# A change to a kernel

A Trainium2 kernel in Tile. Each change is traced through the code before it is run; then its result is given, and at the end why.

## The inputs

The reference program's inputs, by name, type and shape:

~~~text
x: float32 [64, 32, 256]
ctx_512: float32 [64, 257, 64]
L0_xattn_Wq: float32 [256, 256]
L0_xattn_Wkv_expand: float32 [512, 64]
L0_xattn_Wout: float32 [256, 256]
L0_attn_g_norm: float32 [256]
L0_attn_Wq: float32 [256, 2048]
L0_attn_Wkv: float32 [256, 256]
L0_attn_Wout: float32 [2048, 256]
L0_attn_g_out: float32 [256]
L0_ffn_Wr: float32 [16, 256]
L0_ffn_br: float32 [16]
L0_ffn_W1: float32 [1024, 256]
L0_ffn_W2: float32 [256, 1024]
L1_xattn_Wq: float32 [2048, 256]
L1_xattn_w_kc_q: float32 [16, 128, 192]
L1_xattn_w_kc_kv: float32 [16, 128, 64]
L1_xattn_W_qr: float32 [16, 192, 64]
L1_xattn_W_kr: float32 [16, 64, 64]
L1_xattn_Wo: float32 [256, 2048]
L1_attn_Wq: float32 [16, 256, 16]
L1_attn_bq: float32 [16, 16]
L1_attn_Wk: float32 [4, 256, 16]
L1_attn_bk: float32 [4, 16]
L1_attn_Wv: float32 [4, 256, 16]
L1_attn_bv: float32 [4, 16]
L1_ffn_router_w: float32 [256, 8]
L1_ffn_gate_w: float32 [8, 256, 512]
L1_ffn_up_w: float32 [8, 256, 512]
L1_ffn_down_w: float32 [8, 512, 256]
~~~

## The kernel

This version passes the check below. Parts that the changes do not touch are left out, as marked.

~~~python
from contextlib import ExitStack
import concourse.bass as bass
import concourse.tile as tile
from concourse import mybir
from concourse._compat import with_exitstack
F32 = mybir.dt.float32
AF = mybir.ActivationFunctionType
ALU = mybir.AluOpType
AX = mybir.AxisListType
PSUM = bass.MemoryType.PSUM
P = 128
B, S, D = 64, 32, 256
NT = B * S // P
NG = NT // 4
KC = D // P
NKV, DC = 257, 64
NH = 16
# ... lines 18 to 20 left out
DP = D + 4
# ... lines 22 to 27 left out
V_GOUT, V_BR, V_BV, V_GN, V_BQ, V_BK = 0, 256, 272, 336, 338, 340
V_N = 342
def bc(ap, axis, n):
    shape = list(ap.shape)
    shape.insert(axis, n)
    return ap.unsqueeze(axis).to_broadcast(shape)
@with_exitstack
def perceiver_kernel(ctx: ExitStack, tc: tile.TileContext, a: dict, out: bass.AP):
    nc = tc.nc
    const = ctx.enter_context(tc.tile_pool(name="const", bufs=1))
    xtp = ctx.enter_context(tc.tile_pool(name="xtp", bufs=2))
    xnp = ctx.enter_context(tc.tile_pool(name="xnp", bufs=4))
# ... lines 40 to 49 left out
        return pool.tile(shape, F32, name=name)
    def sm(name, shape):
        return small.tile(shape, F32, tag=name.split("_")[0], name=name)
    cst = const.tile([P, C_N], F32, name="cst")
    xf = [const.tile([P, DP], F32, tag=f"x{t}", name=f"x{t}") for t in range(NT)]
    xs = [x[:, :D] for x in xf]
# ... lines 56 to 67 left out
    for o in range(KC):
        nc.sync.dma_start(
            a_kv[0:DC, o * P : (o + 1) * P].rearrange("p (r z) -> p r z", r=4),
# ... lines 71 to 74 left out
    def load_ctxa(g):
        src_ = a["ctxa"].rearrange("d (t c) -> d t c", c=P)[:, 4 * g : 4 * g + 4, :]
        nc.sync.dma_start(ctxa[0:DC, 4 * g : 4 * g + 4, :], src_)
        nc.sync.dma_start(ctxa[DC:P, 4 * g : 4 * g + 4, 0:64], src_[:, :, 64:P])
# ... lines 79 to 81 left out
    vec = const.tile([P, V_N], F32, name="vec")
    nc.sync.dma_start(vec, a["vecs"])
    for t in range(4, NT):
        nc.sync.dma_start(xs[t], a["x"][t * P : (t + 1) * P, :])
    for g in range(1, NG):
# ... lines 87 to 91 left out
    m4 = cst[:, C_M4 : C_M4 + 4]
    caus = cst[:, C_CAUS : C_CAUS + S]
    desc = cst[:, C_DESC : C_DESC + 16]
    pad = const.tile([P, DP], F32, name="pad")
    nc.vector.memset(pad, 0.0)
    nc.vector.memset(pad[:, D : D + 1], 2.0 * B * S)
    srt = dram.tile([NR, DP], F32, name="srt")
# ... lines 99 to 106 left out
    def rstd_of(mv, n, name, power=False):
        if power:
            rs = sm(f"lnr_{name}", [P, n])
            nc.gpsimd.tensor_scalar(rs, mv[:, :, 1], EPS, None, ALU.add)
            nc.gpsimd.tensor_tensor(rs, rs, mhalf[:, 0:n], ALU.pow)
            return rs
        ve = sm(f"lnv_{name}", [P, n])
        nc.vector.tensor_scalar_add(ve, mv[:, :, 1], EPS)
        sd = sm(f"lns_{name}", [P, n])
        nc.scalar.activation(sd, ve, AF.Sqrt)
        rs = sm(f"lnr_{name}", [P, n])
        nc.vector.reciprocal(rs, sd)
        return rs
    def stats(mv_slot, src, name):
# ... lines 121 to 159 stand in the diff
            tp = ps.tile([P, 512], F32, tag="mm", name=f"tp_{name}{g}_{k}")
            for i in range(4):
                nc.tensor.transpose(
                    tp[:, i * P : (i + 1) * P], xn[i][:, k * P : (k + 1) * P], ident
                )
            if gain is None:
                nc.scalar.copy(xT[:, k, :], tp)
            else:
                nc.scalar.activation(xT[:, k, :], tp, AF.Copy, scale=gain[:, k : k + 1])
        return xT
    def transposed_part(xn, xT, ps, k, name):
        tp = ps.tile([P, 512], F32, tag="mm", name=f"tp_{name}_{k}")
        for i in range(4):
            nc.tensor.transpose(tp[:, i * P : (i + 1) * P], xn[i][:, k * P : (k + 1) * P], ident)
        nc.scalar.copy(xT[:, k, :], tp)
    def softmax_rows(s_ps, t, work, name):
        s = work.tile([P, NH, S], F32, tag="s", name=f"s_{name}{t}")
        nc.vector.scalar_tensor_tensor(
            s.rearrange("p (r h) k -> p r (h k)", r=4),
            s_ps[:, :, :P],
            0.25,
            bc(caus4, 1, 4),
            ALU.mult,
            ALU.add,
        )
# ... lines 185 to 196 stand in the diff
        for c in range(4):
            nc.tensor.transpose(pt[:, c * P : (c + 1) * P], sf[:, c * P : (c + 1) * P], ident)
        pT = work.tile([P, 4, P], F32, tag="pT", name=f"pT_{name}{t}")
        nc.scalar.copy(pT.rearrange("p c q -> p (c q)"), pt)
        return pT
    mask2 = const.tile([P, 2], F32, name="mask2")
    nc.vector.tensor_reduce(
        mask2, m8.rearrange("p (r w) -> p w r", r=4), AX.X, ALU.add
    )
    caus4 = const.tile([P, P], F32, name="caus4")
    nc.vector.tensor_copy(caus4.rearrange("p (h k) -> p h k", h=4), bc(caus, 1, 4))
    def by_pairs(dst, src_):
        for k in range(KC):
            for o in range(KC):
                nc.sync.dma_start(
# ... lines 212 to 219 stand in the diff
                    rs = slice(32 * r, 32 * r + 32)
# ... lines 221 to 227 stand in the diff
                    )
        return s_ps
    gn = vec[:, V_GN : V_GN + KC]
    latT = {}
    keys = {}
    mbw = ExitStack()
    mbp = mbw.enter_context(tc.tile_pool(name="mbp", bufs=8))
    wb0 = ExitStack()
    kvp = wb0.enter_context(tc.tile_pool(name="wB0", bufs=2))
    def keys_norm(g):
        latT[g] = ln_group(g, "b", twice=True, act=True, power=g == 0)
    def keys_turn(g, ps):
        latT[g] = transposed(latT[g], ps, g, "b", gain=gn)
    def keys_of(g, ps, part):
        xT = latT[g]
        if part == 0:
            keys[g] = kvp.tile([P, 4, D], F32, tag="kv", name=f"kvb{g}"), sm(f"ssk_b{g}", [P, 4])
        kv, ssk = keys[g]
        for i in range(2 * part, 2 * part + 2):
            kv_ps = ps.tile([P, D], F32, tag="mm", name=f"kvp{g}_{i}")
# ... lines 248 to 255 left out
            nc.scalar.copy(kv[:, i, :], kv_ps)
            junk = kvp.tile([P, P], F32, tag="junk", name=f"junkb{g}_{i}")
            nc.scalar.activation(junk, kv[:, i, :P], AF.Square, accum_out=ssk[:, i : i + 1])
        if part == 1:
            sk = sm(f"sk_b{g}", [P, 4])
            nc.scalar.activation(sk, ssk, AF.Sqrt, bias=keps, scale=1.0 / 16.0)
            rk = sm(f"rk_b{g}", [P, 4])
            nc.vector.reciprocal(rk, sk)
# ... lines 264 to 266 left out
    def turn_keys(g, ps):
        kv = keys[g]
        kT_ps = ps.tile([P, 512], F32, tag="mm", name=f"kTp{g}")
        for i in range(4):
            nc.tensor.transpose(kT_ps[:, i * P : (i + 1) * P], kv[:, i, :P], ident)
        kT = kvp.tile([P, 512], F32, tag="kT", name=f"kTb{g}")
        nc.vector.tensor_copy(kT, kT_ps)
        keys[g] = kT, kv
    with tc.tile_pool(name="wA", bufs=2) as work, tc.tile_pool(
# ... lines 276 to 282 stand in the diff
        nc.sync.dma_start(b_kv, a["b_wkv"].rearrange("(k p) o -> p k o", p=P))
        b_o = weight(wabp, "b_o", [P, NH, D])
        nc.sync.dma_start(b_o, a["b_wo"].rearrange("(h p) o -> p h o", p=P))
        c_1 = weight(wcp, "c_1", [P, KC, 1024])
        nc.sync.dma_start(c_1, a["c_w1T"].rearrange("(k p) o -> p k o", p=P))
# ... lines 288 to 291 left out
        feats, sc, vals, turned, ctxo = {}, {}, {}, {}, {}
        def group(g, part):
            if g >= NG:
                return
            if g not in feats:
                qT = work.tile([P, KC, 512], F32, tag="qT", name=f"qTa{g}")
# ... lines 298 to 304 stand in the diff
                if part == 1:
                    q_ps = ps2.tile([P, 512], F32, tag="mm", name=f"qa{g}_{o}")
                    for k in range(KC):
                        nc.tensor.matmul(
                            q_ps, a_q[:, k, osl], xT[:, k, :], start=(k == 0), stop=(k == KC - 1)
                        )
                    nc.scalar.copy(qT[:, o, :], q_ps)
                if part == 2:
                    k_ps = ps2.tile([P, 512], F32, tag="mm", name=f"ka{g}_{o}")
                    nc.tensor.matmul(
                        k_ps,
                        a_kv[0:DC, osl],
                        ctxa[0:DC, 4 * g : 4 * g + 4, :],
# ... lines 318 to 320 left out
                    for w in range(2):
                        nc.scalar.activation(
                            kd[:, o, :, w, :],
                            k_ps.rearrange("p (b k) -> p b k", b=16),
                            AF.Copy,
                            scale=mask2[:, w : w + 1],
                        )
# ... lines 328 to 336 stand in the diff
            v_ps = [ps2.tile([P, 512], F32, tag="mm", name=f"va{t}_{z}") for z in range(2)]
            for jj in range(2):
                for z in range(2):
                    zs = slice(64 * z, 64 * z + 64)
                    for r in range(4):
                        nc.tensor.matmul(
                            v_ps[z][32 * r : 32 * r + 32, jj * D : (jj + 1) * D],
                            ctxa[zs, t, jj * S : (jj + 1) * S],
                            a_kv[zs, D : 2 * D],
                            start=True,
                            stop=True,
                            tile_position=(64 * z, 32 * r),
                        )
            for z in range(2):
                for jj in range(2):
                    nc.vector.tensor_tensor(
                        vd[:, 2 * z + jj],
                        v_ps[z][:, jj * D : (jj + 1) * D].rearrange(
                            "p (c h d) -> p c h d", c=4, h=4
                        ),
                        bc(bc(m4, 2, 16), 1, 4),
                        ALU.mult,
                    )
        def gather(t):
            pT, vd = turned.pop(t), vals.pop(t)
            o_ps = ps1.tile([P, KC, P], F32, tag="o", name=f"oa{t}")
            for j in range(4):
                for c in range(4):
                    p0 = 64 * (c % 2)
                    nc.tensor.matmul(
                        o_ps[p0 : p0 + 64, c // 2, j * S : (j + 1) * S],
                        vd[:, j, c].rearrange("p h d -> p (h d)"),
                        pT[:, c, j * S : (j + 1) * S],
                        start=True,
                        stop=True,
                    )
            oT = ctxo[t] = work.tile([P, KC, P], F32, tag="oT", name=f"oTa{t}")
            nc.scalar.copy(oT, o_ps)
        def project(t):
            oT = ctxo.pop(t)
            y_ps = ps1.tile([P, D], F32, tag="o", name=f"ya{t}")
            for k in range(KC):
                nc.tensor.matmul(
                    y_ps, oT[:, k, :], a_o[:, k, :], start=(k == 0), stop=(k == KC - 1)
                )
            nc.vector.tensor_add(xs[t], xs[t], y_ps)
# ... lines 383 to 392 stand in the diff
            12: [lambda: keys_of(0, ps2, 0)],
            13: [lambda: keys_of(0, ps2, 1)],
            15: [lambda: turn_keys(0, ps2)],
        }
        for t in range(NT + 2):
            if t + 1 < NT:
                score(t + 1)
            if t > 1:
                project(t - 2)
# ... lines 402 to 411 stand in the diff
    maskd = [dram.tile([16, 512], F32, name=f"maskd{g}") for g in range(NG)]
    choice = {}
    def choose_norm(g, act=True):
        choice[g] = ln_group(g, "r", act=act)
    def choose_turn(g, ps, work):
        xn = choice[g]
        xT = choice[g] = work.tile([P, KC, 512], F32, tag="xTr", name=f"xTr{g}", bufs=1)
        for k in range(KC):
            tp = ps.tile([P, 512], F32, tag="mm", name=f"tpr{g}_{k}")
            for i in range(4):
                nc.tensor.transpose(
                    tp[:, i * P : (i + 1) * P], xn[i][:, k * P : (k + 1) * P], ident
                )
            nc.scalar.copy(xT[:, k, :], tp)
        return xT
    def choose_blocks(g, ps, work):
        xT = choice[g]
        lg = work.tile([P, 4, 16], F32, tag="lg", name=f"lgc{g}", bufs=1)
        l_ps = ps.tile([P, 4, 16], F32, tag="mm", name=f"lpc{g}")
# ... lines 431 to 439 left out
        nc.vector.tensor_tensor(lg, l_ps, bc(vec[:, V_BR : V_BR + 16], 1, 4), ALU.add)
        mx = sm(f"mxc_{g}", [P, 4])
        nc.vector.tensor_reduce(mx, lg, AX.X, ALU.max)
        nc.vector.tensor_tensor(lg, lg, bc(mx, 2, 16), ALU.subtract)
        nc.scalar.activation(lg, lg, AF.Exp)
        su = sm(f"suc_{g}", [P, 4])
        nc.vector.tensor_reduce(su, lg, AX.X, ALU.add)
        ri = sm(f"ric_{g}", [P, 4])
        nc.vector.reciprocal(ri, su)
        nc.vector.tensor_tensor(lg, lg, bc(ri, 2, 16), ALU.mult)
        mask = work.tile([P, 4, 16], F32, tag="mask", name=f"maskc{g}", bufs=1)
        choice[g] = lg, mx, mask
    def choose_best(g, work, rounds):
        lg, mx, mask = choice[g]
        for r in rounds:
            nc.vector.tensor_reduce(mx, lg, AX.X, ALU.max)
            eq = work.tile([P, 4, 16], F32, tag="eq", name=f"eqc{g}_{r}", bufs=1)
            nc.vector.tensor_tensor(eq, lg, bc(mx, 2, 16), ALU.is_equal)
            nc.vector.tensor_tensor(eq, eq, bc(desc, 1, 4), ALU.mult)
            m2 = sm(f"m2c_{g}_{r}", [P, 4])
            nc.vector.tensor_reduce(m2, eq, AX.X, ALU.max)
# ... lines 461 to 470 left out
        mT_ps = ps.tile([16, 512], F32, tag="mm", name=f"mTp{g}")
# ... lines 472 to 476 left out
    def spread_to(mb, g, f):
        src = maskd[g].rearrange("(f z) t -> z f t", z=2)
# ... lines 479 to 524 left out
    def fetch(t, work):
        ct = work.tile([P, 2, NKV], F32, tag="rct", name=f"rct{t}", bufs=1)
        rt = work.tile([P, 2, NKV], F32, tag="rrt", name=f"rrt{t}", bufs=1)
        for z in range(2):
            src = a["ctxT"][:, 4 * t + 2 * z : 4 * t + 2 * z + 2, :]
# ... lines 530 to 553 left out
    with tc.tile_pool(name="wB", bufs=2) as work, tc.tile_pool(
        name="psB", bufs=1, space=PSUM
    ) as ps1, tc.tile_pool(name="psB2", bufs=2, space=PSUM) as ps2, tc.manual_schedule(
        engines={
# ... lines 558 to 562 left out
    ):
# ... lines 564 to 585 left out
        def query_part(n_):
# ... lines 587 to 590 left out
                queries[pair] = work.tile([P, NH, 256], F32, tag="qT", name=f"qTb{pair}")
            qT = queries[pair]
            xT = latT[pair // 2]
            c0 = 256 * (pair % 2)
            q_ps = ps2.tile([P, 2, 256], F32, tag="mm", name=f"qb{pair}_{h2}")
# ... lines 596 to 616 left out
        def similar(t):
            g, i = divmod(t, 4)
            kT = keys[g][0]
            qT, q2 = queries[t // 2], squares.pop(t)
            s_ps = ps1.tile([P, 512], F32, tag="S", name=f"Sb{t}")
# ... lines 622 to 642 left out
        def scale(t):
            s_ps, rq = sims[t]
            nc.vector.reciprocal(rq, rq)
            pT = sims[t] = work.tile([P, 512], F32, tag="pT", name=f"pTb{t}")
            nc.vector.tensor_tensor(pT, s_ps, rq, ALU.mult)
        def power(t):
            nc.scalar.activation(sims[t], sims[t], AF.Exp)
        def share(t):
            pT = sims[t]
            den = ps1.tile([P, 512], F32, tag="W", name=f"denb{t}", bufs=4)
            nc.tensor.matmul(den, blk, pT, start=True, stop=True)
            rd = work.tile([P, 512], F32, tag="rq", name=f"rdb{t}")
            nc.vector.reciprocal(rd, den)
            nc.vector.tensor_tensor(pT, pT, rd, ALU.mult)
        def gather(t):
            g, i = divmod(t, 4)
            kv, pT = keys[g][1], sims.pop(t)
            oT = ctxo[t] = work.tile([P, NH, P], F32, tag="oT", name=f"oTb{t}", bufs=1)
            av = [ps1.tile([P, 512], F32, tag="W", name=f"avb{t}_{j}", bufs=4) for j in range(4)]
            for j in range(4):
                jsl = slice(j * S, (j + 1) * S)
                nc.tensor.matmul(av[j], kv[jsl, i, P:], pT[jsl, :], start=True, stop=True)
            for j in range(4):
                jsl = slice(j * S, (j + 1) * S)
                avr = av[j].rearrange("p (h q) -> p h q", h=NH)
                if j % 2 == 0:
                    nc.vector.tensor_copy(oT[:, :, jsl], avr)
                else:
                    nc.scalar.copy(oT[:, :, jsl], avr)
# ... lines 672 to 678 left out
        def norm_stats(t):
            mv = sm(f"lnm_bo{t}", [P, 1, 2])
            stats(mv[:, 0, :], outs[t], f"bo{t}")
            ve = sm(f"lnv_bo{t}", [P, 1])
# ... lines 683 to 686 left out
        def norm_out(t):
            y_ps, mv, sd = outs.pop(t)
            rs = sm(f"lnr_bo{t}", [P, 1])
# ... lines 690 to 697 left out
        for n_ in range(AHEAD):
# ... lines 699 to 701 left out
        steps = {}
# ... lines 703 to 731 left out
        def spread(g):
            mb = []
            for f in range(8):
                mb.append(mbp.tile([P, 512], F32, tag="mb", name=f"mb{g}_{f}"))
# ... lines 736 to 795 left out
    with tc.tile_pool(name="wC", bufs=2) as work, tc.tile_pool(
        name="psC", bufs=2, space=PSUM
    ) as ps2, tc.manual_schedule(
        engines={mybir.EngineType.PE, mybir.EngineType.Activation}
    ):
# ... lines 801 to 920 left out
        xT = xT_c1
        rot0 = d_context(
            0, w1.tile([P, 4, NKV], F32, name="ct_d0"), w1.tile([P, 4, 2, DC], F32, name="na_d0")
        )
        for g in range(1, NG):
            hs = []
            for f in range(8):
                hs.append(work.tile([P, 512], F32, tag="h", name=f"hc{g}_{f}", bufs=9))
                hidden(g, f, xT, mb[f], hs[f], ps2, "h")()
            if g == 1:
                mb = spread(2)
                xn = ln_group(2, "c", power=True)
# ... lines 933 to 935 left out
            if g == 3:
                xn = ln_group(0, "d", power=True)
# ... lines 938 to 943 left out
            for i in range(4):
                output(g, hs, i, ps2, "y")
                if (g, i) == (1, 1):
                    xT = transposed(xn, ps2, 2, "c")
# ... lines 948 to 952 left out
                if g == 3 and i == 0:
                    latT[0] = transposed(xn, ps2, 0, "d")
# ... lines 955 to 964 left out
    with mbw, wd1:
# ... lines 966 to 968 left out
        with tc.tile_pool(name="wD", bufs=2) as work, tc.tile_pool(
            name="psD", bufs=1, space=PSUM
        ) as ps1, tc.tile_pool(
            name="psD2", bufs=2, space=PSUM
        ) as ps2, tc.manual_schedule(engines={mybir.EngineType.PE}):
# ... lines 974 to 987 stand in the diff
                        q_ps,
                        (e_q if part == 1 else e_k)[:, k, o * P : (o + 1) * P],
                        xT[:, k, :],
                        start=(k == 0),
                        stop=(k == KC - 1),
                    )
                if part == 1:
                    nc.scalar.activation(
                        qT[:, o, :], q_ps, AF.Identity, bias=e_b[:, 0, o : o + 1]
                    )
                else:
                    for w in range(2):
                        nc.scalar.activation(
                            kd[:, o, :, w, :],
                            q_ps.rearrange("p (b k) -> p b k", b=16),
                            AF.Identity,
                            scale=mask2[:, w : w + 1],
                            bias=e_bk[:, o, w : w + 1],
# ... lines 1006 to 1017 left out
            nc.vector.tensor_reduce(of4, ident.rearrange("p (z k) -> p z k", k=4), AX.X, ALU.add)
            nc.vector.tensor_reduce(
                maskj, of4.rearrange("p (r j) -> p j r", r=4)[:, 0:4], AX.X, ALU.add
# ... lines 1021 to 1025 left out
            def last_part(t, o_ps):
                for r in range(4):
                    rs = slice(32 * r, 32 * r + 32)
                    nc.tensor.matmul(
                        o_ps[rs, 1, 0:S],
                        plast[t % 3][rs, :],
                        ident[rs, rs],
# ... lines 1033 to 1049 left out
                    queries[gh] = work.tile([P, 8, 8, S], F32, tag="qT", name=f"qTd{gh}")
                d_queries(gh, r2, ps1, "mm")
            def score(b):
                ct = rot[b // 4][0]
                qT = queries[b // 8]
                probs[b] = pb = work.tile([P, 2, 2, NKV], F32, tag="pp", name=f"pp{b}", bufs=3)
                for u in range(2):
                    s_ps = ps2.tile([P, 2, 512], F32, tag="S", name=f"Sd{b}_{u}")
# ... lines 1058 to 1070 left out
                    for hh in range(2):
                        nc.scalar.activation(
# ... lines 1073 to 1075 left out
                            bias=nm[:, hh : hh + 1],
# ... lines 1077 to 1088 left out
            def turn(b):
                pT = work.tile([P, 2, 512], F32, tag="pT", name=f"pTd{b}")
                for c in range(2):
# ... lines 1092 to 1101 left out
                    else:
                        nc.vector.tensor_copy(pT[:, c, :], pt)
                o_ps = ps1.tile([P, 2, 256], F32, tag="o", name=f"od{b}")
                if b % 4 == 0 and b > 0:
                    last_part(b // 4 - 1, o_ps)
                del probs[b]
                probsT[b] = pT, o_ps
            def gather(b):
                t, j = divmod(b, 4)
                if j == 0:
                    ctxo[t] = work.tile([P, 8, P], F32, tag="co", name=f"co{t}")
                na, (pT, o_ps) = rot[t][1], probsT.pop(b)
                for c in range(2):
                    for hh in range(2):
                        nc.tensor.matmul(
                            o_ps[64 * hh : 64 * hh + 64, 0, :],
                            na[:, j, c, :],
                            pT[:, c, hh * 256 : (hh + 1) * 256],
                            start=(c == 0),
                            stop=(c == 1),
                        )
                nc.vector.tensor_copy(
                    ctxo[t][:, :, j * S : (j + 1) * S],
                    o_ps[:, 0, :].rearrange("p (r q) -> p r q", r=8),
                )
            def project(t):
                co = ctxo.pop(t)
                y_ps = ps1.tile([P, D], F32, tag="mm", name=f"yd{t}")
# ... lines 1130 to 1133 left out
                nc.tensor.matmul(
                    y_ps,
                    lastT.pop(t).rearrange("p j q -> p (j q)"),
# ... lines 1137 to 1140 left out
                nc.vector.tensor_add(xs[t], xs[t], y_ps)
# ... lines 1142 to 1145 left out
            steps, lat = {}, {}
            for g in range(1, NG):
                b0 = 16 * (g - 1)
                steps[b0 + 1] = lambda g=g: lat.update({g: ln_group(g, "d", power=g == 3)})
                def half(k, g=g):
                    if k == 0:
                        latT[g] = xtp.tile([P, KC, 512], F32, tag="xT", name=f"xT_d{g}")
                    transposed_part(lat[g], latT[g], ps1, k, f"d{g}")
# ... lines 1154 to 1162 stand in the diff
                    else e_features(0, z // KC, z % KC, ps1)
                )
            for b in range(NB + 2):
                if b % 4 == 1 and b // 4 + 2 < NT:
                    rotated(b // 4 + 2)
# ... lines 1168 to 1173 left out
                if 1 <= b <= NB:
                    gather(b - 1)
                if b % 4 == 3 or b == NB - 2:
                    r0 = b // 4 * NE * P if b % 4 == 3 else NE * B * S
                    nc.sync.dma_start(
                        srt[r0 : r0 + NE * P].rearrange("(j p) c -> p j c", p=P), bc(pad, 1, NE)
                    )
                if b in steps:
                    steps[b]()
# ... lines 1183 to 1188 left out
                elif b == NB:
                    last_part(NT - 1, ps1.tile([P, 2, 256], F32, tag="o", name="odl"))
                if b == 40:
                    nc.gpsimd.tensor_tensor(e_bk, bc(e_b[:, 1], 2, 2), bc(mask2, 1, KC), ALU.mult)
                if b == 16:
# ... lines 1194 to 1196 left out
                    for k in range(KC):
                        for z in range(4):
                            o, w = divmod(z, 2)
# ... lines 1200 to 1208 left out
                    for z, v0 in enumerate((V_BQ, V_BK)):
# ... lines 1210 to 1217 left out
                    e_v = wep.tile([P, KC, DC], F32, name="e_v")
# ... lines 1219 to 1223 left out
    for e in range(NE):
        for n_, (key, k_) in enumerate((("f_wg", KC), ("f_wu", KC), ("f_wd", 4))):
            nc.sync.dma_start(
                fw[:, e * FE + n_ * 1024 : e * FE + n_ * 1024 + 1024].rearrange(
# ... lines 1228 to 1248 left out
    cum = w1.tile([P, NT + 1, NE], F32, name="cum")
    nc.vector.memset(cum[:, 0, :], 0.0)
    slots = w1.tile([P, NT], mybir.dt.uint32, name="slots")
    for t in range(NT):
        nc.gpsimd.tensor_copy(xf[t][:, D : D + 1], token[:, t : t + 1])
# ... lines 1254 to 1263 stand in the diff
            if part == 0:
                e_group_start(g)
                for k in range(KC):
                    transposed_part(lat.pop(g) if k else lat[g], feats[g][2], ps2, k, f"e{g}")
# ... lines 1268 to 1343 stand in the diff
            for k in range(KC):
                tp = ps2.tile([P, 512], F32, tag="mm", name=f"tpf{ts[0]}_{k}")
                for i in range(len(ts)):
                    nc.tensor.transpose(
                        tp[:, i * P : (i + 1) * P], xn[i][:, k * P : (k + 1) * P], ident
                    )
                nc.scalar.copy(xT[:, k, : len(ts) * P], tp[:, : len(ts) * P])
        def route(ts):
            n_, t0 = len(ts), ts[0]
            xT = rows.pop(ts)
            l_ps = ps2.tile([P, n_, NE], F32, tag="mm", name=f"lpf{t0}")
            for i in range(n_):
# ... lines 1356 to 1363 left out
            rt = sm(f"rtf_{t0}", [P, n_, NE])
            nc.scalar.activation(rt, l_ps, AF.Exp, scale=-1.0)
            nc.vector.tensor_scalar_add(rt, rt, 1.0)
            nc.vector.reciprocal(rt, rt)
            mx = sm(f"mxf_{t0}", [P, n_])
            nc.vector.tensor_reduce(mx, rt, AX.X, ALU.max)
            nc.vector.tensor_tensor(rt, rt, bc(mx, 2, NE), ALU.is_equal)
            nc.vector.tensor_tensor(rt, rt, bc(desc[:, 0:NE], 1, n_), ALU.mult)
            m2 = sm(f"m2f_{t0}", [P, n_])
            nc.vector.tensor_reduce(m2, rt, AX.X, ALU.max)
            nc.vector.tensor_tensor(
                oh[:, t0 : t0 + n_, :], rt, bc(m2, 2, NE), ALU.is_equal
            )
            for i, t in enumerate(ts):
                nc.vector.tensor_add(cum[:, t + 1, :], cum[:, t, :], oh[:, t, :])
                nc.gpsimd.tensor_copy(xf[t][:, D + 1 : D + 2], mx[:, i : i + 1])
        def send(ts):
            n_ = len(ts)
            gs = slice(ts[0], ts[0] + n_)
            rank = ps2.tile([P, n_ * NE], F32, tag="mm", name=f"rank{ts[0]}")
# ... lines 1384 to 1389 left out
            sl = sm(f"slr_{ts[0]}", [P, n_, NE])
            nc.vector.tensor_tensor(
                sl, rank.rearrange("p (t e) -> p t e", e=NE), bc(base, 1, n_), ALU.add
            )
            nc.vector.tensor_tensor(sl, sl, oh[:, gs, :], ALU.mult)
            slf = sm(f"slf_{ts[0]}", [P, n_])
            nc.vector.tensor_reduce(slf, sl, AX.X, ALU.add)
            nc.vector.tensor_copy(slots[:, gs], slf)
            for t in ts:
                d = nc.gpsimd.indirect_dma_start(
                    out=srt,
                    out_offset=bass.IndirectOffsetOnAxis(ap=slots[:, t : t + 1], axis=0),
                    in_=xf[t],
                    in_offset=None,
                ).ins
                for e in sent:
                    tc.declare_no_dep(d, e.name, reason="rows of different tokens")
                sent.append(d)
        def count():
            cnt = ps2.tile([P, NE], F32, tag="mm", name="cnt")
            nc.tensor.matmul(cnt, one, cum[:, NT, :], start=True, stop=True)
            n_t = w1.tile([P, NE, NT], F32, name="n_t")
            nc.vector.tensor_tensor(n_t, bc(cnt, 2, NT), bc(n128, 1, NE), ALU.is_gt)
            tiles = w1.tile([P, NE], F32, name="tiles")
            nc.vector.tensor_reduce(tiles, n_t, AX.X, ALU.add)
            nc.vector.tensor_scalar_mul(tiles, tiles, float(P))
            last = w1.tile([P, NE], F32, name="last")
            nc.vector.tensor_tensor_scan(last, one[:, 0:NE], tiles, 0.0, ALU.mult, ALU.add)
            L = NE - 1
            te = w1.tile([P, NS, L], F32, name="te")
            nc.vector.tensor_tensor(te, bc(ntile, 2, L), bc(last[:, 0:L], 1, NS), ALU.is_ge)
            tef = w1.tile([P, NS], F32, name="tef")
            nc.vector.tensor_reduce(tef, te, AX.X, ALU.add)
            nc.vector.tensor_tensor(te, te, bc(tiles[:, 0:L], 1, NS), ALU.mult)
            row = w1.tile([P, NS], F32, name="row")
            nc.vector.tensor_reduce(row, te, AX.X, ALU.add)
            nc.vector.tensor_sub(row, ntile, row)
            nc.vector.scalar_tensor_tensor(row, tef, float(B * S), row, ALU.mult, ALU.add)
# ... lines 1428 to 1434 left out
        for g in range(3):
            for z, step in enumerate((route_norm, route_turn, route, send)):
                routing[4 * g + 5 + z] = [(step, tuple(range(4 * g, 4 * g + 4)))]
        most, rest = (12, 13, 14), (15,)
        routing[15].append((route_norm, most))
        routing[16] += [(route_turn, most), (route_norm, rest)]
# ... lines 1441 to 1461 stand in the diff
    we0.close()
    with tc.tile_pool(name="wF", bufs=2) as work:
        landed = mybir.DependencyInfo(mybir.DependencyClass.Sync, mybir.DependencyReason.DATA)
        with tc.tile_pool(name="psF", bufs=2, space=PSUM) as ps2, tc.manual_schedule(
            engines={mybir.EngineType.PE}
        ):
            def fetch_rows(j):
                r = work.tile([P, DP], F32, tag="r", name=f"r{j}", bufs=4)
                row = nc.sync.value_load(rowi[0:1, j : j + 1], min_val=0, max_val=NR - P)
                ld = nc.sync.dma_start(r, srt[bass.ds(row, P), :]).ins
                for d in sent:
                    tc.add_manual_dep(ld, d.name, landed, reason="rows of any token")
                xn = work.tile([P, D], F32, tag="xn", name=f"xns{j}")
                nc.vector.tensor_scalar(
                    xn, r[:, :D], r[:, D + 2 : D + 3], r[:, D + 3 : D + 4], ALU.mult, ALU.add
# ... lines 1477 to 1480 left out
                for k in range(KC):
                    nc.tensor.transpose(tp[:, k, :], xn[:, k * P : (k + 1) * P], ident)
                xT = work.tile([P, KC, P], F32, tag="xTs", name=f"xTs{j}")
                nc.scalar.copy(xT, tp)
# ... lines 1485 to 1527 left out
            for j in range(NS + 1):
# ... lines 1529 to 1543 left out
                if j > 0:
                    r, ti, _ = rows_of.pop(j - 1)
# ... lines 1546 to 1630 left out
~~~

## The check

Each version is built for the chip and then run in the instruction-level simulator with its race detector on. The run must end, and the outputs must be finite and agree with the reference within bounds. A version can fail by a data race, a semaphore race, a deadlock, NaN or inf, wrong values, a read of memory that it has not written, or a refusal by the build. The simulator fills memory that was never written with NaN and refuses most reads of bytes that still belong to an earlier tile. Tile gives a tile its slot at its first write; tiles of one tag take their slots in the order in which the code first writes them, while other ready work may be reordered; a deadlock over slots is found when the kernel is built. The race detector takes semaphore waits and drains, with what follows from them, as order. Queue order serves between TensorE's matmuls and transposes, except in the row-tile case below; on another engine it does not order a compute instruction's write after an earlier compute instruction's read, whatever the distance. It also counts as data races, when nothing orders them, two engines on one PSUM bank and 32-partition quadrant, reads included; two matmuls from different row tiles of one tiling mode into one bank and quadrant; and two Pool instructions in which different Q7 cores both read or both write the same 16 partitions, the cores being counted from each operand's start partition. A wait on an engine's compute instruction covers its earlier compute instructions. Most reads of SBUF or PSUM bytes last written under another tensor's name are refused, padding included.

## Change 1, to the kernel above

~~~diff
--- before.py
+++ after.py
@@ -121,39 +121,40 @@
         st = sm(f"lnb_{name}", [P, 6])
         nc.vector.bn_stats(st, src)
         nc.vector.bn_aggr(mv_slot, st)
+    def ln_scale(mv, name, twice=False, power=False):
+        rs = rstd_of(mv, 4, name, power)
+        if twice:
+            v2 = sm(f"lnw_{name}", [P, 4, 2])
+            nc.vector.tensor_tensor(v2[:, :, 1], mv[:, :, 1], rs, ALU.mult)
+            nc.vector.tensor_tensor(v2[:, :, 1], v2[:, :, 1], rs, ALU.mult)
+            rs2 = rstd_of(v2, 4, f"{name}b", power)
+            nc.vector.tensor_tensor(rs2, rs2, rs, ALU.mult)
+            rs = rs2
+        sh = sm(f"lnh_{name}", [P, 4])
+        nc.vector.scalar_tensor_tensor(sh, mv[:, :, 0], -1.0, rs, ALU.mult, ALU.mult)
+        return rs, sh
+    def ln_out(x_, rs, sh, i, name, act=False):
+        y = xnp.tile([P, D], F32, tag="xn", name=f"xn_{name}_{i}")
+        if act:
+            nc.scalar.activation(
+                y, x_, AF.Identity, scale=rs[:, i : i + 1], bias=sh[:, i : i + 1]
+            )
+        else:
+            nc.vector.scalar_tensor_tensor(
+                y,
+                x_,
+                rs[:, i : i + 1],
+                sh[:, i : i + 1].to_broadcast([P, D]),
+                ALU.mult,
+                ALU.add,
+            )
+        return y
     def ln_group(g, name, twice=False, act=False, power=False):
         mv = sm(f"lnm_{name}{g}", [P, 4, 2])
         for i in range(4):
             stats(mv[:, i, :], xs[4 * g + i], f"{name}{g}_{i}")
-        rs = rstd_of(mv, 4, f"{name}{g}", power)
-        if twice:
-            v2 = sm(f"lnw_{name}{g}", [P, 4, 2])
-            nc.vector.tensor_tensor(v2[:, :, 1], mv[:, :, 1], rs, ALU.mult)
-            nc.vector.tensor_tensor(v2[:, :, 1], v2[:, :, 1], rs, ALU.mult)
-            rs2 = rstd_of(v2, 4, f"{name}{g}b", power)
-            nc.vector.tensor_tensor(rs2, rs2, rs, ALU.mult)
-            rs = rs2
-        sh = sm(f"lnh_{name}{g}", [P, 4])
-        nc.vector.scalar_tensor_tensor(sh, mv[:, :, 0], -1.0, rs, ALU.mult, ALU.mult)
-        xn = []
-        for i in range(4):
-            y = xnp.tile([P, D], F32, tag="xn", name=f"xn_{name}{g}_{i}")
-            x_ = xs[4 * g + i]
-            if act:
-                nc.scalar.activation(
-                    y, x_, AF.Identity, scale=rs[:, i : i + 1], bias=sh[:, i : i + 1]
-                )
-            else:
-                nc.vector.scalar_tensor_tensor(
-                    y,
-                    x_,
-                    rs[:, i : i + 1],
-                    sh[:, i : i + 1].to_broadcast([P, D]),
-                    ALU.mult,
-                    ALU.add,
-                )
-            xn.append(y)
-        return xn
+        rs, sh = ln_scale(mv, f"{name}{g}", twice, power)
+        return [ln_out(xs[4 * g + i], rs, sh, i, f"{name}{g}", act) for i in range(4)]
     def transposed(xn, ps, g, name, gain=None):
         xT = xtp.tile([P, KC, 512], F32, tag="xT", name=f"xT_{name}{g}")
         for k in range(KC):
@@ -185,12 +186,7 @@
         mx = sm(f"mx_{name}{t}", [P, NH])
         nc.vector.tensor_reduce(mx, s, AX.X, ALU.max)
         nc.gpsimd.tensor_tensor(s, s, bc(mx, 2, S), ALU.subtract)
-        nc.scalar.activation(s, s, AF.Exp)
-        su = sm(f"su_{name}{t}", [P, NH])
-        nc.vector.tensor_reduce(su, s, AX.X, ALU.add)
-        ri = sm(f"ri_{name}{t}", [P, NH])
-        nc.vector.reciprocal(ri, su)
-        return s, ri
+        return s
     def heads_on_partitions(s, ps, t, work, name):
         pt = ps.tile([P, 512], F32, tag="PT", name=f"ptp_{name}{t}")
         sf = s.rearrange("p h k -> p (h k)")
@@ -212,8 +208,7 @@
                     dst[:, k, o * P : (o + 1) * P].rearrange("p (r z) -> p r z", r=4),
                     src_[k * P : (k + 1) * P, :].rearrange("p (r o z) -> p o r z", r=4, o=2)[:, o],
                 )
-    def scores(ps, qT, kd, i, name):
-        s_ps = ps.tile([P, 4, 512], F32, tag="S", name=f"S_{name}")
+    def scores(s_ps, qT, kd, i):
         for o in range(KC):
             for j in range(4):
                 for r in range(4):
@@ -221,7 +216,7 @@
                     nc.tensor.matmul(
                         s_ps[j * S : (j + 1) * S, r, o * 64 : (o + 1) * 64],
                         qT[rs, o, i * P + j * S : i * P + (j + 1) * S],
-                        kd[rs, o, 4 * i + j].rearrange("p w k -> p (w k)"),
+                        kd[rs, o % kd.shape[1], 4 * i + j].rearrange("p w k -> p (w k)"),
                         start=True,
                         stop=True,
                         tile_position=(32 * r, 32 * j),
@@ -276,7 +271,14 @@
         name="psA", bufs=1, space=PSUM
     ) as ps1, tc.tile_pool(
         name="psA2", bufs=2, space=PSUM
-    ) as ps2, tc.manual_schedule(engines={mybir.EngineType.PE}):
+    ) as ps2, tc.manual_schedule(
+        engines={
+            mybir.EngineType.PE,
+            mybir.EngineType.DVE,
+            mybir.EngineType.Activation,
+            mybir.EngineType.Pool,
+        }
+    ):
         b_q = weight(wabp, "b_q", [P, KC, 2048])
         nc.sync.dma_start(b_q, a["b_wq"].rearrange("(k p) o -> p k o", p=P))
         b_kv = const.tile([P, KC, D], F32, name="b_kv")
@@ -298,7 +300,9 @@
                 kd = work.tile([P, KC, 16, 2, S], F32, tag="kd", name=f"kda{g}")
                 feats[g] = [qT, kd, None]
             if part == 0:
-                feats[g][2] = transposed(ln_group(g, "a", power=True), ps2, g, "a")
+                feats[g][2] = transposed(lat.pop(g), ps2, g, "a")
+            if part == 3 and g + 1 < NG:
+                lat[g + 1] = ln_group(g + 1, "a", power=True)
             qT, kd, xT = feats[g]
             for o in range(KC):
                 osl = slice(o * P, (o + 1) * P)
@@ -328,9 +332,17 @@
         def score(t):
             g, i = divmod(t, 4)
             qT, kd, _ = feats[g]
-            s_ps = scores(ps1, qT, kd, i, f"a{t}")
+            s_ps = ps1.tile([P, 4, 512], F32, tag="S", name=f"S_a{t}")
+            scores(s_ps, qT, kd, i)
             sc[t] = softmax_rows(s_ps, t, work, "a")
-            s, ri = sc[t]
+        def power(t):
+            nc.scalar.activation(sc[t], sc[t], AF.Exp)
+        def share(t):
+            s = sc[t]
+            su = sm(f"su_a{t}", [P, NH])
+            nc.vector.tensor_reduce(su, s, AX.X, ALU.add)
+            ri = sm(f"ri_a{t}", [P, NH])
+            nc.vector.reciprocal(ri, su)
             nc.gpsimd.tensor_tensor(s, s, bc(ri, 2, S), ALU.mult)
         def values(t):
             vd = vals[t] = work.tile([P, 4, 4, 4, NH], F32, tag="vd", name=f"vda{t}", bufs=3)
@@ -383,10 +395,14 @@
         warm = ps2.tile([P, 256], F32, tag="mm", name="warm")
         for _ in range(18):
             nc.tensor.matmul(warm, pad[:, 0:P], pad[:, 0:256], start=True, stop=True)
+        lat = {0: ln_group(0, "a", power=True)}
         for part in (0, 1, 2):
             group(0, part)
         score(0)
         values(0)
+        power(0)
+        lat[1] = ln_group(1, "a", power=True)
+        share(0)
         first = {
             9: [lambda: keys_norm(0)],
             11: [lambda: keys_turn(0, ps2)],
@@ -402,10 +418,14 @@
             if t + 1 < NT:
                 values(t + 1)
             if t < NT:
-                turned[t] = heads_on_partitions(sc.pop(t)[0], ps1, t, work, "a")
+                turned[t] = heads_on_partitions(sc.pop(t), ps1, t, work, "a")
+            if t + 1 < NT:
+                power(t + 1)
             if 1 <= t <= NT:
                 gather(t - 1)
             group(t // 4 + 1, t % 4)
+            if t + 1 < NT:
+                share(t + 1)
             for step in first.get(t, ()):
                 step()
     wa.close()
@@ -974,14 +994,30 @@
             we0 = ExitStack()
             e_w = we0.enter_context(tc.tile_pool(name="wE0", bufs=2, side="right"))
             feats = {}
+            vd = [
+                e_w.tile([P, 4, 4, 4, NH + 1], F32, name=f"vde{z}", bufs=1) for z in range(3)
+            ]
+            def e_values():
+                for vd_ in vd:
+                    nc.gpsimd.memset(vd_, 0.0)
+                    nc.gpsimd.tensor_copy(
+                        vd_.rearrange("p j c h d -> p (j c) h d")[:, :, :, NH], bc(m4, 1, 16)
+                    )
+            def e_bias(g):
+                for t in range(4 * g, 4 * g + 4):
+                    x4 = xs[t].rearrange("p (c h d) -> p c h d", c=4, h=4)
+                    bv = vec[:, V_BV : V_BV + DC].rearrange("p (c d) -> p c d", c=4)
+                    nc.gpsimd.tensor_tensor(x4, x4, bc(bv, 2, 4), ALU.add)
             def e_group_start(g):
                 feats[g] = (
                     e_w.tile([P, KC, 512], F32, tag="qT", name=f"qTe{g}"),
-                    e_w.tile([P, KC, 16, 2, S], F32, tag="kd", name=f"kde{g}"),
+                    e_w.tile([P, 1, 16, 2, S], F32, tag="kd", name=f"kde{g}"),
                     xtp.tile([P, KC, 512], F32, tag="xT", name=f"xT_e{g}"),
                 )
             def e_features(g, part, o, ps):
                 qT, kd, xT = feats[g]
+                if part == 2 and o > 0:
+                    return
                 q_ps = ps.tile([P, 512], F32, tag="mm", name=f"qe{g}_{o}_{part}")
                 for k in range(KC):
                     nc.tensor.matmul(
@@ -1154,9 +1190,12 @@
                 steps[b0 + 3] = lambda half=half: half(0)
                 steps[b0 + 7] = lambda half=half: half(1)
             steps[48] = lambda: lat.update(e=ln_group(0, "e", power=True))
+            steps[49] = lambda: e_bias(0)
+            steps[53] = e_values
             steps[50] = lambda: e_group_start(0)
             steps[61] = lambda: lat.update(e1=ln_group(1, "e", power=True))
-            for z, b_ in enumerate((51, 55, 56, 58, 59, 60)):
+            steps[62] = lambda: e_bias(1)
+            for z, b_ in enumerate((51, 55, 56, 58, 59)):
                 steps[b_] = lambda z=z: (
                     transposed_part(lat["e"], feats[0][2], ps1, z, "e0")
                     if z < KC
@@ -1254,10 +1293,15 @@
     with tc.tile_pool(name="wE", bufs=2) as work, tc.tile_pool(
         name="psE", bufs=1, space=PSUM
     ) as ps1, tc.tile_pool(name="psE2", bufs=2, space=PSUM) as ps2, tc.manual_schedule(
-        engines={mybir.EngineType.PE}
+        engines={
+            mybir.EngineType.PE,
+            mybir.EngineType.DVE,
+            mybir.EngineType.Activation,
+        }
     ):
-        sc, vals, turned = {}, {}, {}
+        sc, turned, mvs = {}, {}, {}
         lat[1] = lat["e1"]
+        s_all = ps1.tile([P, 4, 512], F32, name="S_e")
         def group(g, part):
             if g >= NG:
                 return
@@ -1268,76 +1312,94 @@
             if part in (1, 2):
                 for o in range(KC):
                     e_features(g, part, o, ps2)
-            if part == 3 and g + 1 < NG:
-                lat[g + 1] = ln_group(g + 1, "e", power=True)
+        def norm(g, part):
+            if g >= NG:
+                return
+            if part == 0:
+                mvs[g] = sm(f"lnm_e{g}", [P, 4, 2])
+            if part < 2:
+                for i in (2 * part, 2 * part + 1):
+                    stats(mvs[g][:, i, :], xs[4 * g + i], f"e{g}_{i}")
+            if part == 1:
+                mvs[g] = ln_scale(mvs[g], f"e{g}", power=True)
+            if part == 2:
+                lat[g] = [ln_out(xs[4 * g + i], *mvs[g], i, f"e{g}") for i in range(4)]
+            if part == 3:
+                e_bias(g)
         def score(t):
             g, i = divmod(t, 4)
             qT, kd, xT = feats[g]
-            s_ps = scores(ps1, qT, kd, i, f"e{t}")
-            sc[t] = softmax_rows(s_ps, t, work, "e")
-            v_ps = ps2.tile([P, 4, DC], F32, tag="mm", name=f"ve{t}")
+            scores(s_all, qT, kd, i)
+            sc[t] = softmax_rows(s_all, t, work, "e")
+        def power(t):
+            nc.scalar.activation(sc[t], sc[t], AF.Exp)
+        def values(t):
+            g, i = divmod(t, 4)
+            v_ps = s_all[:, t % 2, P : P + 4 * DC].rearrange("p (j d) -> p j d", j=4)
             for j in range(4):
                 for k in range(KC):
                     for r in range(4):
                         nc.tensor.matmul(
                             v_ps[32 * r : 32 * r + 32, j, :],
-                            xT[:, k, i * P + j * S : i * P + (j + 1) * S],
+                            feats[g][2][:, k, i * P + j * S : i * P + (j + 1) * S],
                             e_v[:, k, :],
                             start=(k == 0),
                             stop=(k == KC - 1),
                         )
-            vb = work.tile([P, 4, DC], F32, tag="vb", name=f"vbe{t}", bufs=1)
-            nc.vector.tensor_tensor(vb, v_ps, bc(vec[:, V_BV : V_BV + DC], 1, 4), ALU.add)
-            vd = vals[t] = work.tile([P, 4, 4, 4, NH], F32, tag="vd", name=f"vde{t}", bufs=3)
-            for j in range(4):
-                nc.gpsimd.tensor_tensor(
-                    vd[:, j],
-                    bc(vb[:, j, :].rearrange("p (g d) -> p g d", g=4), 2, 4),
-                    bc(bc(m4, 2, 16), 1, 4),
-                    ALU.mult,
-                )
+            return v_ps
+        def place_values(t, v_ps):
+            for r in range(4):
+                rs = slice(32 * r, 32 * r + 32)
+                dst = vd[t % 3][rs].rearrange("p j c h d -> p (j c) h d")[:, :, r, :NH]
+                src = v_ps[rs].rearrange("p j (c d) -> p (j c) d", c=4)
+                if r == 0:
+                    nc.vector.tensor_copy(dst, src)
+                else:
+                    nc.scalar.copy(dst, src)
         def gather(t):
-            pT, vd, ri = turned.pop(t), vals.pop(t), sc.pop(t)[1]
-            o_ps = ps1.tile([P, D], F32, tag="o", name=f"oe{t}")
+            pT = turned.pop(t)
+            o_ps = ps1.tile([P, NH, NH + 1], F32, tag="o", name=f"oe{t}")
             for c in range(4):
                 for j in range(4):
                     nc.tensor.matmul(
-                        o_ps[j * S : (j + 1) * S, c * 64 : (c + 1) * 64],
+                        o_ps[j * S : (j + 1) * S, 4 * c : 4 * c + 4, :],
                         pT[:, c, j * S : (j + 1) * S],
-                        vd[:, j, c].rearrange("p h d -> p (h d)"),
+                        vd[t % 3][:, j, c].rearrange("p h d -> p (h d)"),
                         start=True,
                         stop=True,
                     )
+            ri = sm(f"ri_e{t}", [P, NH])
+            nc.vector.reciprocal(ri, o_ps[:, :, NH])
             on = work.tile([P, D], F32, tag="on", name=f"one{t}", bufs=1)
             nc.vector.tensor_tensor(
-                on.rearrange("p (h d) -> p h d", h=NH),
-                o_ps.rearrange("p (h d) -> p h d", h=NH),
-                bc(ri, 2, 16),
-                ALU.mult,
+                on.rearrange("p (h d) -> p h d", h=NH), o_ps[:, :, :NH], bc(ri, 2, 16), ALU.mult
             )
             nc.gpsimd.tensor_tensor(xs[t], xs[t], on, ALU.add)
         rows = {}
         sent = []
         def route_stats(t):
-            rows[t] = sm(f"lnm_f{t}", [P, 1, 2])
-            stats(rows[t][:, 0, :], xs[t], f"f{t}")
+            g, i = divmod(t, 4)
+            if i == 0:
+                rows[g] = sm(f"lnf_{g}", [P, 4, 2])
+            stats(rows[g][:, i, :], xs[t], f"f{t}")
         def route_norm(ts):
+            g, i0 = divmod(ts[0], 4)
             n_ = len(ts)
-            mv = sm(f"lnq_f{ts[0]}", [P, n_, 2])
-            for i, t in enumerate(ts):
-                nc.gpsimd.tensor_copy(mv[:, i, :], rows[t][:, 0, :])
+            mv = rows[g][:, i0 : i0 + n_, :]
+            sc2 = sm(f"lnq_f{ts[0]}", [P, 4, 2])
             rs = rstd_of(mv, n_, f"f{ts[0]}", True)
-            sh = sm(f"lnh_f{ts[0]}", [P, n_])
-            nc.vector.scalar_tensor_tensor(sh, mv[:, :, 0], -1.0, rs, ALU.mult, ALU.mult)
+            nc.vector.tensor_copy(sc2[:, :n_, 0], rs)
+            nc.vector.scalar_tensor_tensor(
+                sc2[:, :n_, 1], mv[:, :, 0], -1.0, rs, ALU.mult, ALU.mult
+            )
             rows[ts] = []
             for i, t in enumerate(ts):
                 y = xnp.tile([P, D], F32, tag="xn", name=f"xn_f{t}")
                 nc.scalar.activation(
-                    y, xs[t], AF.Identity, scale=rs[:, i : i + 1], bias=sh[:, i : i + 1]
+                    y, xs[t], AF.Identity, scale=sc2[:, i, 0:1], bias=sc2[:, i, 1:2]
                 )
                 rows[ts].append(y)
-                nc.gpsimd.tensor_copy(xf[t][:, D + 2 : D + 3], rs[:, i : i + 1])
-                nc.gpsimd.tensor_copy(xf[t][:, D + 3 : DP], sh[:, i : i + 1])
+                nc.gpsimd.tensor_copy(xf[t][:, D + 2 : DP], sc2[:, i, :])
         def route_turn(ts):
             xn = rows[ts]
             xT = rows[ts] = work.tile([P, KC, 512], F32, tag="xTf", name=f"xTf{ts[0]}", bufs=1)
@@ -1441,21 +1503,35 @@
         routing[17] = [
             (route, most), (route_turn, rest), (send, most), (route, rest), (send, rest)
         ]
+        v_ps = {}
         score(0)
+        v_ps[0] = values(0)
+        power(0)
         group(1, 0)
         group(1, 1)
+        place_values(0, v_ps.pop(0))
         for t in range(NT + 1):
             if t + 1 < NT:
                 score(t + 1)
+            if t > 0:
+                gather(t - 1)
+            if t + 1 < NT:
+                v_ps[t + 1] = values(t + 1)
             if t < NT:
-                turned[t] = heads_on_partitions(sc[t][0], ps1, t, work, "e")
+                turned[t] = heads_on_partitions(sc.pop(t), ps1, t, work, "e")
+            if t + 1 < NT:
+                power(t + 1)
             if t > 1:
                 group(t // 4 + 1, t % 4)
-            if t > 0:
-                gather(t - 1)
+            norm(t // 4 + 2, t % 4)
+            if t >= NT - 1:
                 route_stats(t - 1)
             for step, ts in routing.get(t, ()):
                 step(ts)
+            if t + 1 < NT:
+                place_values(t + 1, v_ps.pop(t + 1))
+            if 0 < t < NT - 1:
+                route_stats(t - 1)
         for step, ts in routing[NT + 1]:
             step(ts)
         rowi, tei = count()
~~~

### Trace

1. The diff in order.
- `ln_group` is split into `ln_scale` and `ln_out`; the tags lnr, lnw, lnh and xn stay.
- `softmax_rows` stops after the max subtraction and returns only `s`.
- `scores` takes a PSUM tile and indexes `kd[rs, o % kd.shape[1], ...]`.
- wA orders PE, DVE, Activation and Pool; `lat` carries normalised groups; `power` and `share` are split from `score`.
- wD gains three persistent `vd` tiles [P,4,4,4,17], `e_values` and `e_bias`; `kd` loses its second `o` plane; step 60 goes, 49, 53 and 62 come.
- wE orders PE, DVE and Activation, and uses one `s_all` for scores and values. `norm` is spread over four trips, the denominator comes from column 16 of `vd`, and the route statistics are regrouped under tag lnf.

2. Does the `ln_group` split change values? `ln_scale` receives `mv` and the former name `f"{name}{g}"`. The second scale still multiplies `rs2` by `rs`, and `sh` is still -mean·rs. With `twice`, `rs` and `rs2` share tag lnr and are both live, so in the passing version that tag already has at least two slots. Unchanged arithmetic.

3. wA order. The prologue writes `lat[0]`, `group(0,0)` pops it, then come `score(0)`, `power(0)`, `lat[1]` and `share(0)`. Trip t=0 pops `lat[1]` in `group(1,0)`; t=3 runs `group(1,3)`, writing `lat[2]`; t=4 pops it; t=7 writes `lat[3]`; t=11 fails `g + 1 < NG`. The four xn slots are released by transposes earlier on PE each time. `keys_norm(0)` at t=9 follows the transposes at t=8.

4. Could four fixed orders in wA wait in a circle? In trip t, `power(t+1)` on Activation needs Pool's subtraction from `score(t+1)`, emitted first. `share(t+1)` follows it on DVE and Pool, while `heads_on_partitions(t)` needs `share(t)` from the previous trip. For tag s (work, two slots), `s_{t+1}` needs the slot of `s_{t-1}`, whose last reader is `heads(t-1)`. Tag o alternates between `project(t-2)` (DVE evacuates) and `gather(t-1)` (ACT evacuates); neither waits on later code. At t=15, `power(16)` and `share(16)` are guarded. No circle appears.

5. Is one key plane enough in E? For e, shape[1] is 1, so both `o` read plane 0, written by `e_features(0,2,0)` for w=0,1. The removed value code, `bc(vb... g=4, 2, 4)`, gives all four heads of chunk c the group c, and chunk c is row group r in the score layout (`s_ps[:, r, ...]`). So a key group belongs to r and does not depend on `o`. The lines that load `e_k` and its bias are left out; the printed layout agrees. The five steps 51, 55, 56, 58, 59 give z=0..4: two transposes, q0, q1, k0. Only the unneeded z=5 is gone. New keys 49, 53, 62 collide with none of 1, 3, 7, 17, 19, 23, 33, 35, 39, 48, 50, 61.

6. `e_bias`. It adds bv[c·16+d] to channel (c,h,d). Since softmax weights sum to one, this equals the removed bias on `vb`. Does normalisation see it? Group 0 is normalised at 48 and biased at 49; group 1 at 61 and 62; groups 2 and 3 have `ln_out` in part 2 and the bias in part 3. Each group once, after its reads; Tile orders the Pool write after them.

7. `vd` and the denominator. `memset` covers 4·4·4·17 floats, then column 16 gets `m4[p,h]`: both shapes are [P,16,4]. `place_values` writes, for quadrant r, [32,16,16] into head slot r; the other head slots keep zero for ever, because every trip rewrites the same ones. A gather matmul reads 68 columns and writes `o_ps[32 rows, 4c:4c+4, :]`, contiguous; 16·17·4 = 1088 bytes, one bank. Column 16 is the sum of exponentials for that head. Writer before reader: step 53, then `place_values(0)` before `gather(0)`. Rewriting `vd[t%3]` follows the PE read three tiles earlier through Tile's dependencies.

8. PSUM in E: `s_all` four banks, PT one, o one, mm two, eight in all. Scores use columns 0–127 of bank r, so row tile r stays in its own bank. Values use columns 128–383 of bank t%2 with K=128, another tiling mode, so the row-tile hazard within one mode does not arise.

9. Does a clear of written-bits damage a sum? The Trainium skill's PSUM page says that `first_mm` clears bits, not data, over bank × written quadrants. In `values`, for each j, k=0 runs over all r, then k=1; only the same j's columns still accumulate. Scores are finished single matmuls. The next j's clear leaves finished data intact.

10. Bank collision: `softmax_rows` reads all banks on DVE, and ACT later reads bank t%2. Between them PE writes that bank in `values`: it must wait for DVE's read, and ACT waits for PE. In `place_values`, DVE takes quadrant 0 and ACT quadrants 1–3; the same skill page makes the hazard one of bank × quadrant. `scores(t+2)` comes after `place_values(t+1)` in code, and Tile serializes same-bank pairs of two engines within a tile. Closed.

11. xn slots in E. t=2: `norm(2,2)` writes four after `group(1,0)` has released. t=4: `group(2,0)` releases. t=5: `route_norm((0..3))` writes four. t=6: `norm(3,2)` wants four, before `route_turn` in the same trip reads the old four. Deadlock? DVE stalls at `ln_out`. PE's work up to `route_turn` is score(7), gather(5), values(7), heads(6), group(2,2); the DVE work of these steps, softmax(7) and that of gather(5), precedes the stall. ACT's kd and xTf copies need nothing from stalled DVE. So PE reaches the transposes and releases the slots; DVE resumes. At t=8 `group(3,0)` releases, before t=9. Closed.

12. Small tags across trips: `lnr_e3` lives from t=5 to t=6 beside `lnr_f0`, two slots, available by step 2. lnf: `rows[1]` is first written at the end of t=5, after `route_norm` read `rows[0]`. At t=15 `route_stats(14)` precedes `route_norm(most)`; at t=16 `route_stats(15)` precedes `rest`. Every slice read is written.

13. `sc2` columns 0 and 1 are rs and sh, copied to D+2:D+4, the previous order. The scalar operands are [P,1] fp32.

14. Space in wD: `vd` adds 3·4352 = 13056 bytes, `kd` gives back 8192, net 4864. The total cannot be formed from the printed lines. wE drops 13312 bytes of vd and vb.

15. No fault follows. The riskiest access is `norm(3,2)` taking xn slots ahead of `route_turn`, closed by PE's independence from DVE in step 11; next is `s_all` shared by scores and values, closed by steps 9 and 10. The unseen space total and key load remain. The forecast is a pass.

Verdict before the run: it passes the check (chance of passing: 77 in 100).

### Result

The version passed the check. It also gave the right result on a Trainium2 chip.

## Why change 1 passed

A near version read memory that it had not written, or went out of bounds:

~~~text
RuntimeError: Attempt to read data for sbuf tensor lnf_3_11174 (id: 1639) accessed memory that's partially uninitialized
~~~

From that version to this one:

~~~diff
--- before.py
+++ after.py
@@ -1525,9 +1525,11 @@
                 group(t // 4 + 1, t % 4)
             norm(t // 4 + 2, t % 4)
+            if t >= NT - 1:
+                route_stats(t - 1)
             for step, ts in routing.get(t, ()):
                 step(ts)
             if t + 1 < NT:
                 place_values(t + 1, v_ps.pop(t + 1))
-            if t > 0:
+            if 0 < t < NT - 1:
                 route_stats(t - 1)
         for step, ts in routing[NT + 1]:
~~~

The easiest break is the read of `rows[g]` at the end of the loop. `route_stats(t)` fills slot `t % 4` of the `lnf` tile, and `route_norm(ts)` reads `rows[g][:, i0 : i0 + n_, :]`.

For groups 0 to 2 `route_norm` runs at trip `4 * g + 5`, and the last slot was written at the end of trip 4g+4. Group 3 has no such gap. `routing[15]` normalises tiles 12, 13 and 14, and `routing[16]` normalises tile 15, in the trips whose `route_stats(t - 1)` supplies tile 14 and tile 15.

The near version called `route_stats(t - 1)` only after the routing steps, under `if t > 0:`. At trip 15 the `lnf` tile of group 3 then held slots 0 and 1 while slots 0 to 2 were read. The message names `lnf_3` and says "partially uninitialized", which fits. The reader is likely Pool's `nc.gpsimd.tensor_scalar(rs, mv[:, :, 1], EPS, None, ALU.add)`.

This version adds `if t >= NT - 1:` before the routing steps and narrows the late call to `0 < t < NT - 1`, so each tile still gets its statistics once. The deciding rule, that a read needs bytes already written, comes from the check and the message.

The trace in hindsight. The forecast was right. Step 12 decided it: "At t=15 `route_stats(14)` precedes `route_norm(most)`; at t=16 `route_stats(15)` precedes `rest`" is the order that the near version lacked. The closing step ranked `norm(3,2)` and `s_all` as riskier. Recounted and right: 1088 bytes in `o_ps`, 4352 bytes per `vd`, a net 4864 bytes, 13312 bytes dropped, eight PSUM banks. The pass settles for the build the doubts on xn slots in step 11 and on space in steps 14 and 15. Step 2's slot count for lnr, used again in step 12, and step 5's layout of `e_k` rest on left-out lines; the right result on the chip supports the layout.

To carry over. When statistics of several tiles are gathered into one shared tile, check for the last, differently split group that each slot's writer stands before its reader within the trip, since the regular groups may have a trip of slack that the last lacks.
